# A change to a kernel

A Trainium2 kernel in raw Bass. Each change is traced through the code before it is run; then its result is given, and at the end why.

## The inputs

From the reference program:

~~~python
kernel_name = 'mk_gnn_resnorm_d4_gnn_r8_4827f5'
~~~

The reference program's inputs, by name, type and shape:

~~~text
x: float32 [1250, 768]
src: int32 [20000]
dst: int32 [20000]
edge_type_34: int32 [20000]
edge_weight1: float32 [20000, 1]
L0_gnn_W_ah: float32 [768, 768]
L0_gnn_b_ah: float32 [768]
L0_gnn_W0: float32 [768, 768]
L0_gnn_a_src0: float32 [4, 192]
L0_gnn_a_dst0: float32 [4, 192]
L0_gnn_b0: float32 [768]
L0_gnn_W1: float32 [768, 768]
L0_gnn_a_src1: float32 [4, 192]
L0_gnn_a_dst1: float32 [4, 192]
L0_gnn_b1: float32 [768]
L0_gnn_W2: float32 [768, 768]
L0_gnn_a_src2: float32 [4, 192]
L0_gnn_a_dst2: float32 [4, 192]
L0_gnn_b2: float32 [768]
L0_gnn_W_out: float32 [2304, 768]
L0_gnn_b_out: float32 [768]
L1_gnn_W: float32 [768, 768]
L1_gnn_b: float32 [768]
L2_gnn_W: float32 [64, 64]
L2_gnn_attn_l: float32 [1, 12, 64]
L2_gnn_attn_r: float32 [1, 12, 64]
L2_gnn_W_res: float32 [64, 64]
L3_gnn_W_rel: float32 [34, 768, 768]
L3_gnn_W_root: float32 [768, 768]
L3_gnn_b_rgcn: float32 [768]
L3_gnn_W_gcn: float32 [768, 768]
L3_gnn_b_gcn: float32 [768]
~~~

## The kernel

This version passes the check below. Parts that the changes do not touch are left out, as marked.

~~~python
from contextlib import ExitStack, contextmanager
import concourse.bass as bass
from concourse import mybir
F32 = mybir.dt.float32
F32R = mybir.dt.float32r
BF16 = mybir.dt.bfloat16
I32 = mybir.dt.int32
U16 = mybir.dt.uint16
ALU = mybir.AluOpType
ACT = mybir.ActivationFunctionType
AX = mybir.AxisListType.X
P = 128
N = 1250
NT = (N + P - 1) // P
NP = NT * P
D = 768
KC = D // P
HALF = D // 2
E = 20000
EP, ET = 125, 160
R = 34
RT = (E + R * (P - 1)) // P + 1
GT = 4
BG = (E + NT * (GT * P - 1)) // (GT * P)
BT = BG * GT
CW = NP + R
REC = 4
NONE = -1.0e30
# ... lines 29 to 31 left out
WORK = 5 * KC * D
WAYS = 8
class Steps:
    def __init__(self, eng, sem, carrier=None):
        self.eng, self.sem, self.base, self.k, self.carrier = eng, sem, 0, 0, carrier
# ... lines 37 to 40 left out
    def count(self, ins):
        ins.then_inc(self.sem, 1)
        self.k += 1
# ... lines 44 to 48 left out
    def loop(self, times, per):
        start = self.base + self.k
        with self.eng.Fori(0, times) as i:
            self.base, self.k = start + i * per, 0
            yield i
            assert self.k == per, (self.k, per)
        self.base, self.k = start + times * per, 0
def build(nc, a, out):
    ctx = ExitStack()
    with ctx:
        def sb(name, shape, dt=F32):
            return ctx.enter_context(nc.sbuf_tensor(name, shape, dt))
        def sem(name):
            return ctx.enter_context(nc.semaphore(name))
# ... lines 63 to 70 left out
        agg2_d = dram("agg2_d", (NP, D))
# ... lines 72 to 76 left out
        inv_d = dram("inv_d", (NP * R, 1))
        lrow_d = dram("lrow_d", (24 * NT, P))
        shift_d = dram("shift_d", (12, 3, NP), BF16)
        cnt = sb("cnt", [P, NT * NP], U16)
        ct = sb("ct", [P, NT * CW], U16)
        ident = sb("ident", [P, P])
        ones = sb("ones", [P, P])
# ... lines 84 to 90 left out
        dinv = sb("dinv", [P, NT])
# ... lines 92 to 94 left out
        with nc.sbuf_tensor("mask1", [P, NT * NP], BF16) as mask1, nc.sbuf_tensor("work", [P, WORK], F32) as work, \
             nc.sbuf_tensor("hbuf", [P, NT * (D + 12)], F32) as hbuf:
            pass
        with nc.sbuf_tensor("xsplit7", [P, 8 * D], F32R) as xsplit7:
# ... lines 99 to 104 left out
        ps = ctx.enter_context(nc.psum_tensor("ps", [P, 8, 512], F32))
        psf = ps[:, :, :].rearrange("p b n -> p (b n)")
        cnt3 = cnt[:, :].rearrange("p (j n) -> p j n", j=NT)
        mask1v = mask1[:, :].rearrange("p (j n) -> p j n", j=NT)
        ct3 = ct[:, :].rearrange("p (j n) -> p j n", j=NT)
        mask2v = ct[:, :].bitcast(BF16).rearrange("p (j n) -> p j n", j=NT)
        drec3 = drec[:, :].rearrange("p (k c) -> p k c", c=REC)
        class Carve:
            def __init__(self, region, size):
                self.region, self.size, self.at = region, size, 0
# ... lines 115 to 126 left out
        def meet(eng):
            meetings[eng] = meetings.get(eng, 0) + 1
            eng.drain().then_inc(met, 1)
            eng.wait_ge(met, 5 * meetings[eng])
# ... lines 131 to 135 left out
        class Dense:
            def __init__(self, name, rows, weights, w_at, rows_at, xt_at, bias=None, bias_at=None, beside=None, split=None, single=False, pieces=1):
                self.split = split
                self.single, self.pieces = single, pieces
                self.beside = beside
                self.rows, self.w, self.K = rows, weights, len(rows)
                self.w_at, self.rows_at, self.xt_at = w_at, rows_at, xt_at
                self.bias, self.bias_at = bias, bias_at
                self.pick = f"w_in{dense_counts['stages'] % 2}"
                dense_counts["stages"] += 1
                self.w_in, self.rows_in = dense_sems[self.pick], dense_sems["rows_in"]
                self.turned = dense_sems["turned"]
                self.taken = dense_sems["taken"]
                self.product = dense_sems["product"]
                self.emptied = dense_sems["emptied"]
                K, nw = self.K, 16 * (self.K * pieces + (bias is not None))
                self.b = dict(dense_counts)
                for key, more in ((self.pick, nw), ("rows_in", 16 * K * (NT // 2)), ("turned", K * (NT + 2)), ("taken", K * NT),
                                  ("product", NT + 2), ("emptied", NT + 2)):
                    dense_counts[key] += more
                self.all_turned = dense_counts["turned"]
                self.all_products = dense_counts["product"]
# ... lines 158 to 185 left out
            def multiply(self, pe):
# ... lines 187 to 192 left out
                def turn(i, u, r):
# ... lines 194 to 196 left out
                    if K > 1 and q >= 2:
                        pe.wait_ge(self.taken, self.b["taken"] + 2 * K * i + q - 1)
# ... lines 199 to 201 left out
                    last.then_inc(self.turned, 1)
                def times(i, u):
                    j = 2 * i + u
                    pe.wait_ge(self.taken, self.b["taken"] + K * (j + 1))
                    pe.wait_ge(self.emptied, self.b["emptied"] + j + 1)
# ... lines 207 to 240 left out
            def multiply_single(self, pe, between):
                pe.wait_ge(self.turned, self.b["turned"] + 0)
                pe.wait_ge(self.product, self.b["product"])
                pe.sem_inc(self.turned, 2)
                pe.sem_inc(self.product, 2)
                def turn(j):
# ... lines 247 to 250 left out
                    last.then_inc(self.turned, 1)
                def times(j):
                    pe.wait_ge(self.emptied, self.b["emptied"] + j + 2)
# ... lines 254 to 263 left out
                for j in range(NT):
                    pe.wait_ge(self.taken, self.b["taken"] + j + 1)
# ... lines 266 to 269 left out
            def take(self, act, i, u, col=None, step=None):
                K, j = self.K, 2 * i + u
                act.wait_ge(self.product, self.b["product"] + j + 1)
                for r in range(K):
                    q = K * u + r
                    act.wait_ge(self.turned, self.b["turned"] + 2 * K + 2 * K * i + q + 1)
# ... lines 276 to 288 left out
                    ins.then_inc(self.taken, 1)
# ... lines 290 to 296 left out
            def low_rows(self, v, i, u):
                _, _, xhi, xlo, (_, s_x), n = self.split
                v.wait_ge(self.taken, self.b["taken"] + 2 * i + u + 1)
# ... lines 300 to 318 left out
        class Norm:
            used = 0
            def __init__(self):
                self.var, self.root = norm_var, norm_root
                self.b = NT * Norm.used
                Norm.used += 1
            def vector(self, v, step, z, j):
# ... lines 326 to 331 left out
                v.tensor_scalar(small[:, 14:15], mv[:, 1:2], EPS_LN, None, ALU.add).then_inc(self.var, 1)
# ... lines 333 to 335 left out
            def scalar(self, act, j):
                act.wait_ge(self.var, self.b + j + 1)
                act.activation(small[:, 15:16], small[:, 14:15], ACT.Sqrt).then_inc(self.root, 1)
# ... lines 339 to 370 left out
        s_h = [sem(f"h_out{u}") for u in range(2)]
        s_recs = sem("records_in")
        W_AH = Dense("ah", [a["x"]], [a["L0_gnn_W_ah"]], w_slots[0], rows1, xt1, a["L0_gnn_b_ah"], brow1, single=True)
        W_H = [Dense(f"h{l}", [xa_d], [a[f"L0_gnn_W{l}"]], w_slots[(l + 1) % 2], rows1, xt1, single=(l == 2)) for l in range(3)]
# ... lines 375 to 382 left out
        s_vecs, s_hready, s_hread = sem("attention_vectors_in"), sem("h_tile_ready"), sem("h_tile_read")
        def sp_phase1(sp):
# ... lines 385 to 399 left out
            for l in range(3):
                if l:
                    sp.wait_ge(W_AH.product, (W_AH if l == 1 else W_H[0]).all_products)
                    W_H[l].load(sp)
                sp.wait_ge(W_AH.turned, (W_AH if l == 0 else W_H[l - 1]).all_turned)
                W_H[l].stream(sp)
        def act_phase1(act, step):
            act.sem_inc(W_AH.emptied, 2)
            for u in range(2):
                act.sem_inc(s_x1[u], 16)
                act.sem_inc(s_h[u], 16)
            def empty_x1(j, u, i):
# ... lines 412 to 414 left out
                act.sem_inc(W_AH.emptied, 1)
                act.dma_start(xa_d[bass.ds(j * P, P), :], outs1[:, u, 0:D]).then_inc(s_x1[u], 16)
# ... lines 417 to 423 left out
            for l in range(3):
                act.sem_inc(W_H[l].emptied, 2)
                def empty_h(j, u, i):
                    act.wait_ge(W_H[l].product, W_H[l].b["product"] + j + 3)
                    act.wait_ge(s_h[u], 16 * (i + 1) + 16 * l * (NT // 2))
                    act.wait_ge(s_hread, NT * l + j + 1)
# ... lines 430 to 433 left out
                    act.sem_inc(W_H[l].emptied, 1)
                    act.sem_inc(s_hready, 1)
                    act.dma_start(h_d[l][bass.ds(j * P, P), :], outs1[:, u, :]).then_inc(s_h[u], 16)
                W_H[l].take_and_empty(act, step.loop, 4, empty_h)
        WITH_TILE = 2
        def pe_phase1(pe):
            pe.wait_ge(s_const, 2)
            def offsets(j):
                if j == 1:
                    pe.wait_ge(s_rowsum, 1)
                    pe.matmul(ps[:, 4, HALF:HALF + R + NT], tri[0:EP, :], small[0:EP, 0:R + NT], start=True, stop=True)
                    pe.matmul(ps[:, 5, HALF:HALF + R + NT], ones[0:EP, :], small[0:EP, 0:R + NT], start=True, stop=True).then_inc(s_offs, 1)
            W_AH.multiply_single(pe, offsets)
            pe.wait_ge(s_offtaken, 1)
            for s in W_H[0:2]:
                s.multiply(pe)
            pe.sem_inc(s_ctp, 2)
            def counts(j):
# ... lines 452 to 462 stand in the diff
            src, dst, typ = (edges[:, k, :] for k in range(3))
            step(v.tensor_scalar(ibuf[:, 0, :], dst, 7, None, ALU.arith_shift_right))
# ... lines 465 to 519 left out
            v.sem_inc(s_hread, 2)
            def projected(l, j, u):
                v.wait_ge(s_hready, NT * l + j + 1)
                project(v, step, outs1[:, u, :].rearrange("p (h c) -> p h c", h=4)[:, :, 0:192], avecs[l], prod1, lr0[l], j, 4)
                v.sem_inc(s_hread, 1)
# ... lines 525 to 528 left out
            v.sem_inc(s_cta, 2)
            v.wait_ge(s_recs, 16)
            dve_compare(v, 0, 0)
            for j in range(NT):
                for k in range(WITH_TILE * j, WITH_TILE * (j + 1)):
                    dve_compare(v, k + 1, (k + 1) % 2)
                    dve_add(v, step, k)
                    if k == WITH_TILE * j:
                        projected(2, j, j % 2)
            k0 = WITH_TILE * NT
            pairs = (BG - 1 - k0) // 2
# ... lines 540 to 550 stand in the diff
            step(g.memset(ident[:, :], 0.0))
            step(g.affine_select(out=ident[:, :], in_=ident[:, :], compare_op=ALU.not_equal, fill=1.0,
                                 base=0, pattern=[[-1, P]], channel_multiplier=1))
            step(g.affine_select(out=tri[:, :], in_=ones[:, :], compare_op=ALU.is_gt, fill=0.0,
                                 base=0, pattern=[[1, P]], channel_multiplier=-1))
            step(g.iota(iota[:, :], [[1, NP]], base=0, channel_multiplier=0))
# ... lines 557 to 567 left out
            g.dma_start(drec[:, :], dstrec_d.rearrange("(p k) c -> p (k c)", p=P)).then_inc(s_recs, 16)
            scatter(g, 0)
            step(g.memset(relrec[:, 2 * RT:], 0))
            g.dma_start(relrec[:, 0:2 * RT], relrec_d.rearrange("(p k) c -> p (k c)", p=P)).then_inc(s_recs, 16)
            g.wait_ge(s_recs, 32)
        def scatter(g, which):
            before = 0 if which == 1 else 16 * (ET // WAYS)
            for t in range(ET):
                w = t % WAYS
                if before or t >= WAYS:
                    g.wait_ge(s_scat[w], before + 16 * (t // WAYS))
# ... lines 579 to 581 left out
            for w in range(WAYS):
                g.wait_ge(s_scat[w], before + 16 * (ET // WAYS))
        c2 = Carve(hbuf, NT * (D + 12))
        oh_t = c2(2 * GT * P, BF16).rearrange("p (u n) -> p u n", u=2 * GT)
        oh_s = c2(2 * GT * CW, BF16).rearrange("p (u n) -> p u n", u=2 * GT)
# ... lines 587 to 593 stand in the diff
                    group(2 * i + u, u)
            if BG % 2:
                group(BG - 1, 0)
        def dve_compare(v, k, u):
            v.wait_ge(s_ctp, k + 1)
            slots = slice(GT * u, GT * (u + 1))
            dr = drec3[:, bass.ds(GT * k, GT), :]
            v.tensor_tensor(oh_t[:, slots, :], iota[:, 0:P].unsqueeze(1).to_broadcast([P, GT, P]),
                            dr[:, :, 1].unsqueeze(2).to_broadcast([P, GT, P]), ALU.is_equal)
            v.tensor_tensor(oh_s[:, slots, NP:CW], iota[:, 0:R].unsqueeze(1).to_broadcast([P, GT, R]),
                            dr[:, :, 2].unsqueeze(2).to_broadcast([P, GT, R]), ALU.is_equal)
# ... lines 605 to 628 stand in the diff
        s_crow = sem("count_rows")
        s_row, s_rused, s_cout = sem("plain_rows"), sem("plain_rows_used"), sem("counts_copied")
        s_cturn = sem("counts_turned")
        s_inv = sem("inverse_counts")
        s_invd = sem("inverse_counts_stored")
        s_deg = sem("degrees")
        s_root = sem("degree_roots")
        def dve_phase3(v, step):
# ... lines 637 to 669 stand in the diff
                act.wait_ge(s_cturn, j + 1)
                act.wait_ge(s_rused, j + 1)
# ... lines 672 to 683 stand in the diff
                    turned(2 * i + u, u)
# ... lines 685 to 694 stand in the diff
            last.then_inc(att_sems[0][0], 1)
        def act_lr_rows(act, n, lrt):
            act.wait_ge(att_sems[0][0], n)
            act.activation(lrt[0:12 * NT, :], ps[0:12 * NT, 7, 0:2 * P], ACT.Copy).then_inc(att_sems[0][1], 1)
# ... lines 699 to 703 left out
        att_sems = ([sem(f"att_{n}") for n in ("columns_turned", "columns_copied", "rows_stored")],
                    *([sem(f"att_{n}{u}") for u in range(k)] for n, k in (("l_row_in", 2), ("r_row_in", 2), ("shift_row_in", 2),
                                                                         ("features_in", 3), ("head_stored", 2))),
# ... lines 707 to 716 stand in the diff
                self.b0 = 6 if self.narrow else 3
                self.tpb = NT // self.banks
                cv = Carve(work, WORK)
                self.Lb = [cv(N) for _ in range(2)]
                self.Rb = [cv(N)]
                self.lrt = cv(2 * P)
                self.Rb.append(cv(N))
                self.p = [cv(NP) for _ in range(3)]
                self.junk = cv(N)
                self.o = [cv(NT * C) for _ in range(2)]
                if self.narrow:
                    self.flat = cv(NP)[0:C + 1, :]
                    self.feat = lambda h, s: ft[:, s, h * (C + 1):(h + 1) * (C + 1)]
                else:
                    h5 = Carve(hbuf, NT * (D + 12))
                    self.slots = [h5(NT * (C + 1)).rearrange("p (j c) -> p j c", j=NT) for _ in range(3)]
                    self.feat = lambda h, s: self.slots[h % 3][:, s, :]
                self.l2, self.r4 = cv(24 * NT), cv(24 * NT)
                self.mh = [cv(NT) for _ in range(2)]
# ... lines 736 to 741 stand in the diff
                H, T = self.H, NT * self.H
                self.at = {"l_row": 8 * H, "r_row": 8 * H, "shift_row": 8 * H, "stored": 8 * H, "cols": 1, "max": T, "c": H, "c_out": 16 * H,
                           "relu": 3 * T, "add": 3 * T, "exp": 3 * T, "p": T, "agg": T, "free": 5 * H, "out": H}
                if not self.narrow:
                    self.at = {n: 0 for n in self.at}
                (self.rows, self.s_L, self.s_R, self.s_c_in, self.s_feat, self.s_stored, self.s_cols, self.s_max, self.s_c, self.s_c_out,
                 self.s_relu, self.s_add, self.s_exp, self.s_p, self.s_agg, self.s_free, self.s_out, self.s_flat, self.s_back,
# ... lines 749 to 755 stand in the diff
                        sp.wait_ge(self.s_max, self.at["max"] + NT * (h - 1))
                    sp.dma_start(self.Lb[h % 2], self.row(self.columns[h][0])).then_inc(self.s_L[h % 2], 16)
                def r_row(h):
                    if h >= 2:
                        sp.wait_ge(self.s_relu, self.at["relu"] + 3 * NT * (h - 1))
                    sp.dma_start(self.Rb[h % 2], self.row(self.columns[h][1])).then_inc(self.s_R[h % 2], 16)
                def features(h):
                    if self.narrow:
                        return
                    if h >= 3:
# ... lines 766 to 771 stand in the diff
                                 allow_slow_non_contiguous=True).then_inc(self.s_c_out, 16)
                    sp.wait_ge(self.s_c_out, self.at["c_out"] + 16 * (h + 1))
                    if h >= 2:
# ... lines 775 to 785 stand in the diff
                    if h + 3 < H:
                        l_row(h + 3)
                    if h + 1 < H:
                        r_row(h + 1)
                    if h + 2 < H:
                        features(h + 2)
                        shift(h + 2)
            def pool(self, g, beside=lambda h: None):
                C = self.C
                for h in range(self.H):
                    beside(h)
                    g.wait_ge(self.s_out, self.at["out"] + h + 1)
                    dram, h0 = self.outs[h]
                    g.dma_start(dram.rearrange("(j p) n -> p j n", p=P)[:, :, h0 * C:(h0 + 1) * C],
# ... lines 800 to 806 stand in the diff
                        return
                    h, j = divmod(t, NT)
                    if j == 0:
                        v.wait_ge(self.s_L[h % 2], self.at["l_row"] + 16 * (h // 2 + 1))
                    if t:
                        v.wait_ge(self.s_max, self.at["max"] + t)
                    step.carry()
                    v.tensor_tensor_reduce(self.junk, self.mask[:, j, 0:N], self.Lb[h % 2], 1.0, NONE, ALU.add, ALU.max,
                                           self.mh[h % 2][:, j:j + 1]).then_inc(self.s_max, 1)
                    if j == NT - 1:
                        shifts(h)
                def shifts(h):
# ... lines 819 to 826 left out
                    if h >= 2:
                        v.wait_ge(self.s_c_out, self.at["c_out"] + 16 * (h - 1))
# ... lines 829 to 832 left out
                    v.tensor_tensor(b[2], self.d, b[1], ALU.subtract).then_inc(self.s_c, 1)
                def weigh(q):
                    p = self.p[q % 3]
                    v.wait_ge(self.s_exp, self.at["exp"] + 3 * (q + 1))
                    v.scalar_tensor_tensor(p[:, 0:N], p[:, 0:N], 1.0, cnt3[:, q % NT, 0:N], ALU.min, ALU.mult).then_inc(self.s_p, 1)
                def evict(h):
# ... lines 839 to 849 left out
                    for b in range(self.banks):
                        ins = v.tensor_tensor(o[:, b], acc[:, b, :, 0:C], den[:, b].unsqueeze(2).to_broadcast([P, self.tpb, C]), ALU.mult)
                        ins.then_inc(self.s_free, 1)
                    v.wait_ge(self.s_free, self.at["free"] + self.banks * (h + 1))
                    v.sem_inc(self.s_out, 1)
                step.count(v.tensor_scalar(self.l2, lr[:, 0:24 * NT], SLOPE, None, ALU.mult))
# ... lines 856 to 869 stand in the diff
            def pe(self, pe):
                H, C = self.H, self.C
                def add(q):
# ... lines 873 to 875 left out
                    def piece(b, c0, c1):
                        if s == 0 and b == 0:
                            pe.wait_ge(self.s_c_in[h % 2], self.at["shift_row"] + 16 * (h // 2 + 1))
# ... lines 879 to 891 left out
                def total(q):
# ... lines 893 to 898 left out
                    if self.narrow:
                        for k, n0 in enumerate(range(0, NP, 512)):
                            n1 = min(NP, n0 + 512)
# ... lines 902 to 910 left out
                    for dt in range(NT):
# ... lines 912 to 914 left out
                        last = pe.matmul(ps[:, self.b0 + b, t * (C + 1):(t + 1) * (C + 1)], p[:, dt * P:(dt + 1) * P], self.feat(h, s),
                                         start=(s == 0 and t == 0), stop=(s == NT - 1), skip_group_check=True)
                        if dt == NT - 1:
# ... lines 918 to 927 stand in the diff
                for q in range(NT * H):
# ... lines 929 to 934 stand in the diff
                    if q >= NT * H:
                        return
                    h, s = divmod(q, NT)
                    c0, c1 = self.CUTS[b]
                    if s == 0 and b == 0:
                        act.wait_ge(self.s_R[h % 2], self.at["r_row"] + 16 * (h // 2 + 1))
# ... lines 941 to 943 left out
                    act.activation(ps[:, b, 0:c1 - c0], self.Rb[h % 2][:, c0:c1], ACT.Relu, bias=lr[:, col:col + 1]).then_inc(self.s_relu, 1)
                def exponent(q, b):
# ... lines 946 to 950 left out
                    act.wait_ge(self.s_add, self.at["add"] + 3 * q + b + 1)
                    act.activation(self.p[q % 3][:, c0:c1], ps[:, b, 0:c1 - c0], ACT.Exp, bias=self.l2[:, col:col + 1], scale=1.0 - SLOPE)\
                       .then_inc(self.s_exp, 1)
                def sums_out(h):
# ... lines 955 to 957 left out
                    for k, n0 in enumerate(range(0, NP, 512)):
                        n1 = min(NP, n0 + 512)
                        act.activation(self.flat[:, n0:n1], ps[0:self.C + 1, 3 + k, 0:n1 - n0], ACT.Copy).then_inc(self.s_flat, 1)
                act.wait_ge(self.s_primed, 6 if self.narrow else 3)
# ... lines 962 to 967 stand in the diff
                    relu(q + 1, 0)
                    exponent(q, 2)
                    relu(q + 1, 1)
                    relu(q + 1, 2)
                    if self.narrow and q >= NT and q % NT == 1:
# ... lines 973 to 979 stand in the diff
        def gather_inverses(g, first, last):
            for k in range(first, last):
                g.indirect_dma_start(out=invs[:, k:k + 1], out_offset=None, in_=inv_d,
                                     in_offset=bass.IndirectOffsetOnAxis(relrec[:, 2 * k + 1:2 * k + 2], 0)).then_inc(s_invs, 16)
        def store_tiles(g, step, ready, slots, dst, stored, before=0):
            def store(j, u):
                g.wait_ge(ready, before + j + 1)
                step.carry()
                n = tile_rows(j) if dst is out else P
                g.dma_start(dst[bass.ds(j * P, n), :], slots[0:n, u, :]).then_inc(stored[u], 16)
# ... lines 990 to 994 left out
            for u in range(2):
                g.wait_ge(stored[u], 8 * before + 16 * (NT // 2))
# ... lines 997 to 1047 left out
        def dve_wout(v, step):
            def split(l, c):
# ... lines 1050 to 1053 left out
                step(v.tensor_tensor(wsplit[:, at + KC * D:at + KC * D + D], w, wsplit[:, at:at + D].bitcast(F32), ALU.subtract))
                if c == KC - 1:
# ... lines 1056 to 1061 stand in the diff
                for j in range(2):
# ... lines 1063 to 1068 stand in the diff
                        split(l + 1, c)
                    if l == 0:
                        v.wait_ge(s_b4, 16 * NT)
                    v.wait_ge(d.product, d.b["product"] + j + 3)
                    step(v.tensor_tensor(halves(z), d.psum(j % 2), halves(z), ALU.add))
                    v.sem_inc(d.emptied, 1)
# ... lines 1075 to 1088 left out
        conv_sems = {n: sem("conv_" + n) for n in ("b_in", "g", "cols", "agg", "emptied", "ready", "w_split", "x_low", "g_high", "cols_low")}
        conv_sems.update(x_in=two("conv_x_in"), stored=two("conv_stored"))
        class Convolution:
            def __init__(self, turn, rows, weight, bias, x_dram, out_dram):
                self.bias, self.out_dram, self.n = bias, out_dram, turn
                whi, wlo, glo = (wsplit[:, 0:KC * D], wsplit[:, KC * D:2 * KC * D], wsplit[:, 2 * KC * D:2 * KC * D + NT * D])
                xhi, xlo = (xsplit[:, k * 2 * D:(k + 1) * 2 * D].rearrange("p (u n) -> p u n", u=2) for k in range(2))
                xp, wp = Carve(xplain[:, :], NT * NP // 2 - 4 * D), Carve(wplain[:, :], KC * D)
                self.dense = Dense("conv", [rows], [weight], work[:, 3 * KC * D:4 * KC * D].rearrange("p (c n) -> p c n", c=KC),
                                   xp(2 * D).rearrange("p (u r n) -> p u r n", u=2, r=1),
                                   xp(2 * D).rearrange("p (u c n) -> p u c n", u=2, c=KC),
                                   split=(whi, wlo, xhi, xlo, (conv_sems["w_split"], conv_sems["x_low"]), turn))
                self.col, self.col_lo = ([wsplit[:, (2 * k + u) * NP:(2 * k + u + 1) * NP].rearrange("p (s n) -> p s n", s=NT)
                                          for u in range(2)] for k in range(2))
                self.g, self.g_lo = hsplit[:, 0:NT * D], glo
                self.brow = wp(D)
                self.xs = wp(2 * D).rearrange("p (u n) -> p u n", u=2)
                self.z = wp(2 * D).rearrange("p (u n) -> p u n", u=2)
                self.s_ghi, self.s_collo = conv_sems["g_high"], conv_sems["cols_low"]
                self.x_dram = x_dram
                self.x_in, self.stored = conv_sems["x_in"], conv_sems["stored"]
                self.s_b_in, self.s_g, self.s_cols, self.s_ready = (conv_sems[n] for n in ("b_in", "g", "cols", "ready"))
                self.s_agg, self.s_emptied = conv_sems["agg"], conv_sems["emptied"]
                self.at = turn * NT
                self.at2 = turn * (NT + 2)
                self.norm = Norm()
            def sp(self, sp):
                self.dense.stream(sp)
                sp.dma_start(self.brow, self.bias.partition_broadcast(P)).then_inc(self.s_b_in, 16)
                with sp.Fori(0, NT // 2) as i:
                    for u in range(2):
                        j = 2 * i + u
                        sp.wait_ge(self.s_emptied, self.at2 + j + 1)
                        sp.dma_start(self.xs[:, u, :], self.x_dram[bass.ds(j * P, P), :]).then_inc(self.x_in[u], 16)
            def act(self, act, step):
# ... lines 1124 to 1129 left out
                def column(j, u):
                    act.wait_ge(self.s_agg, self.at2 + j + 1)
                    act.activation(self.col[u], cnt3[:, :, bass.ds(j * P, P)], ACT.Copy).then_inc(self.s_cols, 1)
# ... lines 1133 to 1156 left out
            def dve(self, v, step):
                v.sem_inc(self.dense.emptied, 2)
# ... lines 1159 to 1161 left out
                def low_g(j, u):
# ... lines 1163 to 1165 left out
                    v.sem_inc(d.emptied, 1)
# ... lines 1167 to 1175 left out
                def low_column(j, u):
                    v.wait_ge(self.s_cols, self.at + j + 1)
# ... lines 1178 to 1221 left out
        def sp_heads(sp):
# ... lines 1223 to 1228 left out
            with sp.Fori(0, NT // 2) as i:
                for u in range(2):
                    j = 2 * i + u
                    sp.wait_ge(s_turn5, j + 1)
                    sp.dma_start(rows5[:, u, :], x2_d[bass.ds(j * P, P), :]).then_inc(s_rows5[u], 16)
# ... lines 1234 to 1260 left out
        def act_heads(act, step):
# ... lines 1262 to 1264 left out
            with step.loop(NT // 2, 4) as i:
# ... lines 1266 to 1271 left out
                for u in range(2):
                    j = 2 * i + u
                    act.wait_ge(s_res5[u], 16 * (i + 1))
                    for hf in range(2):
                        act.wait_ge(s_prod5, 2 * j + hf + 3)
                        for b, n in ((0, 2), (1, 1)):
                            blocks = ps[:, 4 + 2 * hf + b, 0:n * 2 * P].rearrange("p (c k m) -> p c k m", k=2, m=P)
                            head = 6 * hf + 4 * b
                            act.activation(hbuf[:, bass.ds(j * (D + 12) + head * 65, 65 * 2 * n)].rearrange("p (c h m) -> p c h m", h=2, m=65)[:, :, :, 0:64],
                                           blocks[:, :, 0, :].rearrange("p c (h m) -> p c h m", h=2), ACT.Copy)
                            ins = act.activation(res5[:, u, head * 64:head * 64 + n * P].rearrange("p (c m) -> p c m", m=P),
                                                 blocks[:, :, 1, :], ACT.Copy)
                        step(ins)
                        act.sem_inc(s_free5, 1)
# ... lines 1286 to 1292 stand in the diff
                step.count(v.tensor_tensor(blk, blk, ident[:, :], op))
            step.wait()
# ... lines 1295 to 1299 left out
        def sp_join(sp):
            W_ROOT.load(sp)
            def parts(j, u, i):
                if not isinstance(i, int) or i:
                    sp.wait_ge(s_st6[u], 16 * i)
                for t, src in zip(in6, (agg2_d, res_d, x2_d)):
                    sp.dma_start(t[:, u, :], src[bass.ds(j * P, P), :]).then_inc(s_in6[u], 16)
# ... lines 1307 to 1347 left out
        def dve_rel(v, step):
            v.sem_inc(s_split7, 1)
            with step.loop(R // 2, 2 * KC) as i:
                for u in range(2):
# ... lines 1352 to 1355 left out
                    for c in range(KC):
# ... lines 1357 to 1359 left out
                        ins = v.tensor_tensor(wlo7[:, at:at + D], w, whi7[:, at:at + D].bitcast(F32), ALU.subtract)
                    ins.then_inc(s_split7, 1)
        def pool_rel(g, step):
# ... lines 1363 to 1371 left out
            g.wait_ge(W_ROOT.turned, W_ROOT.all_turned)
# ... lines 1373 to 1380 left out
        def pe_rel(pe):
# ... lines 1382 to 1384 left out
            def turn(u, gathers, k):
# ... lines 1386 to 1415 left out
        def act_rel(act, step):
# ... lines 1417 to 1419 left out
            def empty(j, u, i):
                act.wait_ge(W_ROOT.product, W_ROOT.b["product"] + j + 3)
                step(act.activation(halves(hbuf[:, bass.ds(j * D, D)]), W_ROOT.psum(u), ACT.Copy))
                act.sem_inc(W_ROOT.emptied, 1)
# ... lines 1424 to 1436 left out
            def store(k, u, stores):
# ... lines 1438 to 1442 left out
                act.dma_start(msg_d[bass.ds(k * P, P), :], msg7[:, u % 2, :]).then_inc(s_msgst[u % 2], 16)
# ... lines 1444 to 1482 left out
        def pe_sum(pe):
            def group(k, u, gathers):
# ... lines 1485 to 1487 left out
                pe.wait_ge(s_g8[u], 16 * GT * gathers)
# ... lines 1489 to 1500 left out
        def dve_sum(v, step):
            v.tensor_copy(rows8, drec3[:, :, 3]).then_inc(s_idx8, 1)
            def select(k, u):
                if not isinstance(k, int) or k >= 2:
                    v.wait_ge(s_sum8, k - 1)
                v.tensor_tensor(sel8[:, GT * u:GT * (u + 1), :], iota[:, 0:P].unsqueeze(1).to_broadcast([P, GT, P]),
                                drec3[:, bass.ds(GT * k, GT), 1].unsqueeze(2).to_broadcast([P, GT, P]), ALU.is_equal).then_inc(s_sel8, 1)
            def add(k, u):
# ... lines 1509 to 1529 left out
        block = ctx.enter_context(nc.Block())
        @block.sync
# ... lines 1532 to 1542 stand in the diff
            sp_wout(sp)
            meet(sp)
            conv1.sp(sp)
# ... lines 1546 to 1559 left out
            meet(sp)
        @block.tensor
# ... lines 1562 to 1568 stand in the diff
                d.multiply(pe)
            meet(pe)
            conv1.pe(pe)
            meet(pe)
# ... lines 1573 to 1578 stand in the diff
            meet(pe)
            pe_sum(pe)
# ... lines 1581 to 1584 left out
        @block.scalar
        def _(act):
# ... lines 1587 to 1593 stand in the diff
            meet(act)
            conv1.act(act, step)
# ... lines 1596 to 1598 left out
            act_lr_rows(act, 2, att2.lrt)
# ... lines 1600 to 1607 left out
        @block.vector
        def _(v):
# ... lines 1610 to 1617 stand in the diff
            conv1.dve(v, step)
            meet(v)
# ... lines 1620 to 1622 left out
            att2.dve(v, step)
            meet(v)
            self_loops(v, step, ALU.add)
            v.sem_inc(W_ROOT.emptied, 2)
# ... lines 1627 to 1633 left out
            meet(v)
        @block.gpsimd
# ... lines 1636 to 1642 stand in the diff
            pool_wout(g, step)
            meet(g)
# ... lines 1645 to 1678 left out
~~~

## The check

Each version is built for the chip and then run in the instruction-level simulator with its race detector on. The run must end, and the outputs must be finite and agree with the reference within bounds. A version can fail by a data race, a semaphore race, a deadlock, NaN or inf, wrong values, a read of memory that it has not written, or a refusal by the build. The simulator fills memory that was never written with NaN and refuses most reads of bytes that still belong to an earlier tile.

## Change 1, to the kernel above

~~~diff
--- before.py
+++ after.py
@@ -452,11 +452,16 @@
                 for k in range(WITH_TILE * j, WITH_TILE * (j + 1)):
                     pe_group(pe, k, k % 2)
             W_H[2].multiply_single(pe, counts)
-            with pe.Fori(0, (BG - WITH_TILE * NT) // 2) as i:
-                for u in range(2):
-                    pe_group(pe, 2 * i + WITH_TILE * NT + u, u)
-            for k in range(BG - (BG - WITH_TILE * NT) % 2, BG):
-                pe_group(pe, k, k % 2)
+            first = WITH_TILE * NT
+            pe_group(pe, first, 0)
+            pe.wait_ge(s_hread, 2 + 3 * NT)
+            pe_lr_rows(pe, 1)
+            pe.wait_ge(W_H[2].emptied, W_H[2].b["emptied"] + NT + 2)
+            with pe.Fori(0, (BG - 1 - first) // 2) as i:
+                for u in (1, 0):
+                    pe_group(pe, 2 * i + first + 2 - u, u, alternate=True)
+            for k in range(BG - (BG - 1 - first) % 2, BG):
+                pe_group(pe, k, k % 2, alternate=True)
         def dve_phase1(v, step):
             v.wait_ge(s_edges, 48)
             v.wait_ge(s_const, 2)
@@ -540,11 +545,11 @@
             with step.loop(pairs, 2) as i:
                 for u in range(2):
                     dve_compare(v, 2 * i + k0 + u + 1, 1 - u)
-                    dve_add(v, step, 2 * i + k0 + u)
+                    dve_add(v, step, 2 * i + k0 + u, u)
             for k in range(k0 + 2 * pairs, BG):
                 if k + 1 < BG:
                     dve_compare(v, k + 1, (k + 1) % 2)
-                dve_add(v, step, k)
+                dve_add(v, step, k, k % 2)
         def pool_phase1(g, step):
             step(g.memset(ones[:, :], 1.0))
             g.sem_inc(s_const, 1)
@@ -587,7 +592,7 @@
         s_oh = sem("onehots")
         s_ctp = sem("count_products")
         s_cta = sem("counts_added")
-        counted = psf[:, 4 * 512:4 * 512 + CW]
+        counted = [psf[:, b * 512:b * 512 + CW] for b in (4, 0)]
         def group_loop(fori, group):
             with fori(BG // 2) as i:
                 for u in range(2):
@@ -605,24 +610,27 @@
             for w in range(GT):
                 one = drec3[:, bass.ds(GT * k + w, 1), :].rearrange("p k c -> p (k c)")
                 v.tensor_scalar(oh_s[:, GT * u + w, 0:NP], iota[:, :], one[:, 0:1], None, ALU.is_equal).then_inc(s_oh, 1)
-        def dve_add(v, step, k):
+        def dve_add(v, step, k, u=0):
             if isinstance(k, int) and k == 0:
                 v.wait_ge(s_tables, 1)
             b = v.value_load(group_dst[0:1, bass.ds(k, 1)], min_val=0, max_val=NT - 1)
             v.wait_ge(s_ctp, k + 3)
             c = ct[:, bass.ds(b * CW, CW)]
-            step(v.tensor_tensor(c, counted, c, ALU.add))
+            step(v.tensor_tensor(c, counted[u], c, ALU.add))
             v.sem_inc(s_cta, 1)
-        def pe_group(pe, k, u):
-            pe.wait_ge(s_cta, k + 2)
+        def pe_group(pe, k, u, alternate=False):
+            pe.wait_ge(s_cta, k + (1 if alternate else 2))
+            sums = counted[u if alternate else 0]
             for w in range(GT):
                 pe.wait_ge(s_oh, GT * k + w + 1)
                 for n0 in range(0, CW, 512):
                     n1 = min(n0 + 512, CW)
-                    last = pe.matmul(counted[:, n0:n1], oh_t[:, GT * u + w, :], oh_s[:, GT * u + w, n0:n1],
+                    last = pe.matmul(sums[:, n0:n1], oh_t[:, GT * u + w, :], oh_s[:, GT * u + w, n0:n1],
                                      start=(w == 0), stop=(w == GT - 1))
             last.then_inc(s_ctp, 1)
         c3 = Carve(work, WORK)
+        c3(4 * KC * D)
+        turned_ps = [psf[:, 3 * 512 + u * NP:3 * 512 + (u + 1) * NP] for u in range(2)]
         crow = c3(2 * NP).rearrange("p (u n) -> p u n", u=2)
         deg = c3(NT)
         inv = c3(NT * R).rearrange("p (j r) -> p j r", j=NT)
@@ -637,33 +645,34 @@
             step(v.tensor_scalar(inv, ct3[:, :, NP:CW], 1.0, None, ALU.max))
             step(v.reciprocal(inv, inv))
             v.sem_inc(s_inv, 1)
+            step(v.tensor_reduce(deg, ct3[:, :, NP:CW], AX, ALU.add))
+            step(v.tensor_scalar(deg, deg, 1.0, None, ALU.add))
+            v.sem_inc(s_deg, 1)
             v.sem_inc(s_rused, 2)
-            with step.loop(NT // 2, 8) as i:
-                for u in range(2):
-                    j = 2 * i + u
-                    row, c = crow[:, u, :], ct[:, bass.ds(j * CW, NP)]
-                    v.wait_ge(s_row, j + 1)
-                    dg = crow[:, u, bass.ds(j * P, P)]
-                    step(v.tensor_tensor(dg, dg, ident[:, :], ALU.add))
-                    v.sem_inc(s_crow, 1)
-                    step.count(v.tensor_scalar(mask1[:, bass.ds(j * NP, NP)], row, 0.0, NONE, ALU.is_equal, ALU.mult))
-                    step.count(v.tensor_scalar(ct[:, bass.ds(j * CW, NP)].bitcast(BF16), c, 0.0, NONE, ALU.is_equal, ALU.mult))
-                    step(v.tensor_reduce(deg[:, bass.ds(j, 1)], row, AX, ALU.add))
-                    v.sem_inc(s_rused, 1)
-            v.sem_inc(s_deg, 1)
-            v.wait_ge(s_root, 1)
-            step(v.reciprocal(dinv[:, :], dinv[:, :]))
+        def dve_mask(v, step, j):
+            row = crow[:, j % 2, :]
+            v.wait_ge(s_row, j + 1)
+            dg = row[:, j * P:(j + 1) * P]
+            step(v.tensor_tensor(dg, dg, ident[:, :], ALU.add))
+            v.sem_inc(s_crow, 1)
+            step(v.tensor_scalar(mask1[:, j * NP:(j + 1) * NP], row, 0.0, NONE, ALU.is_equal, ALU.mult))
+            v.sem_inc(s_rused, 1)
+        def dve_mask2(v, step, j):
+            c = ct[:, j * CW:j * CW + NP]
+            step.count(v.tensor_scalar(c.bitcast(BF16), c, 0.0, NONE, ALU.is_equal, ALU.mult))
         def pe_phase3(pe):
             pe.sem_inc(s_cturn, 2)
-            pe.wait_ge(s_hread, 2 + 3 * NT)
-            pe_lr_rows(pe, 1)
+            pe.wait_ge(s_cta, 2 + BG)
+            att0.prime(pe)
             with pe.Fori(0, NT // 2) as i:
                 for u in range(2):
                     j = 2 * i + u
                     pe.wait_ge(s_crow, j + 1)
                     pe.wait_ge(s_cout, j + 1)
-                    for s in range(NT):
-                        last = pe.transpose(psf[:, u * 2048 + s * P:u * 2048 + (s + 1) * P], crow[:, u, s * P:(s + 1) * P], ident[:, :])
+                    for k, s in enumerate((0, 1, 2, 3, 4, 5, 6, 7, 8, 9) if u == 0 else (2, 3, 4, 5, 6, 7, 8, 9, 0, 1)):
+                        if k == 8:
+                            pe.wait_ge(s_cout, j + 2)
+                        last = pe.transpose(turned_ps[u][:, s * P:(s + 1) * P], crow[:, u, s * P:(s + 1) * P], ident[:, :])
                     last.then_inc(s_cturn, 1)
         def act_phase3(act):
             def row(j, u):
@@ -672,12 +681,14 @@
                 act.activation(crow[:, u, :], ct[:, bass.ds(j * CW, NP)], ACT.Copy).then_inc(s_row, 1)
             def turned(j, u):
                 act.wait_ge(s_cturn, j + 3)
-                act.activation(cnt3[:, :, bass.ds(j * P, P)], psf[:, u * 2048:u * 2048 + NP].rearrange("p (s n) -> p s n", n=P), ACT.Copy)\
+                act.activation(cnt3[:, :, bass.ds(j * P, P)], turned_ps[u].rearrange("p (s n) -> p s n", n=P), ACT.Copy)\
                    .then_inc(s_cout, 1)
             act.sem_inc(s_cout, 2)
             act_lr_rows(act, 1, att0.lrt)
             act.wait_ge(s_cta, 2 + BG)
             row(0, 0)
+            act.wait_ge(s_deg, 1)
+            act.activation(dinv[:, :], deg, ACT.Sqrt).then_inc(s_root, 1)
             with act.Fori(0, NT // 2 - 1) as i:
                 for u in range(2):
                     row(2 * i + u + 1, 1 - u)
@@ -685,10 +696,6 @@
             row(NT - 1, 1)
             turned(NT - 2, 0)
             turned(NT - 1, 1)
-            act.wait_ge(s_deg, 1)
-            act.activation(dinv[:, :], deg, ACT.Sqrt).then_inc(s_root, 1)
-            for u in range(2):
-                act.wait_ge(s_h[u], 16 * (3 * NT // 2 + 1))
         def pe_lr_rows(pe, n):
             for k in range(2):
                 last = pe.transpose(ps[0:12 * NT, 7, k * P:(k + 1) * P], lr[:, k * 12 * NT:(k + 1) * 12 * NT], ident[:, :])
@@ -707,10 +714,12 @@
                     *(sem(f"att_{n}") for n in (
                         "columns_ready", "maxima_taken", "shift_ready", "shift_stored", "relu_ready", "shift_added", "exp_ready",
                         "weights_ready", "summed", "sums_free", "head_ready", "sums_copied", "turned_back", "banks_primed")))
+        first_turned = [sem("att_first_shift_turned"), sem("att_first_shift_copied")]
         class Attention:
             H, CUTS = 12, [(0, 418), (418, 834), (834, N)]
-            AHEAD = NT
-            def __init__(self, C, mask, columns, outs, isolated):
+            AHEAD = 4
+            def __init__(self, turn, C, mask, columns, outs, isolated):
+                self.turn = turn
                 self.C, self.mask, self.columns, self.outs, self.isolated = C, mask, columns, outs, isolated
                 self.narrow = C < P
                 self.banks = 2 if self.narrow else 5
@@ -736,6 +745,8 @@
                 self.y, self.z, self.M, self.c, self.den = (cv(NT) for _ in range(5))
                 self.d = cv(NT)
                 self.ones3 = cv(P, BF16, 3)
+                self.ident = cv(P, BF16)
+                self.turned = cv(P, BF16, 3 * NT)
                 self.parts = [cv(3 * NT, BF16) for _ in range(2)]
                 self.crow = [cv(NP, BF16, 3) for _ in range(2)]
                 self.used = cv.at
@@ -749,7 +760,7 @@
                  self.s_primed) = att_sems
             def row(self, v):
                 return lrow_d[v:v + NT, :].rearrange("j p -> (j p)")[0:N].partition_broadcast(P)
-            def sp(self, sp):
+            def sp(self, sp, before=lambda: None):
                 H = self.H
                 def l_row(h):
                     if h >= 2:
@@ -766,6 +777,11 @@
                         sp.wait_ge(self.s_agg, self.at["agg"] + NT * (h - 2))
                     sp.dma_start(self.slots[h % 3], h_d[h // 4].rearrange("(j p) n -> p j n", p=P)[:, :, (h % 4) * 193:(h % 4 + 1) * 193])\
                       .then_inc(self.s_feat[h % 3], 16)
+                def first_shift():
+                    sp.wait_ge(first_turned[1], self.turn)
+                    sp.dma_start(shift_d[0].rearrange("t (j p) -> (t j) p", p=P), self.turned).then_inc(self.s_c_out, 16)
+                    sp.wait_ge(self.s_c_out, self.at["c_out"] + 16)
+                    sp.dma_start(self.crow[0], shift_d[0]).then_inc(self.s_c_in[0], 16)
                 def shift(h):
                     sp.wait_ge(self.s_c, self.at["c"] + h + 1)
                     sp.dma_start(shift_d[h].rearrange("t (j p) -> p t j", p=P), self.parts[h % 2].rearrange("p (t j) -> p t j", t=3),
@@ -775,11 +791,12 @@
                         sp.wait_ge(self.s_add, self.at["add"] + 3 * NT * (h - 1))
                     sp.dma_start(self.crow[h % 2], shift_d[h]).then_inc(self.s_c_in[h % 2], 16)
                 l_row(0)
+                r_row(0)
                 l_row(1)
-                r_row(0)
+                before()
                 features(0)
                 features(1)
-                shift(0)
+                first_shift()
                 l_row(2)
                 shift(1)
                 for h in range(H):
@@ -800,7 +817,7 @@
                                 self.o[h % 2].rearrange("p (j c) -> p j c", j=NT)).then_inc(self.s_stored[h % 2], 16)
                 for u in range(2):
                     g.wait_ge(self.s_stored[u], self.at["stored"] + 16 * (self.H // 2))
-            def dve(self, v, step):
+            def dve(self, v, step, before=lambda j: None):
                 H, C = self.H, self.C
                 def maximum(t):
                     if t >= NT * H:
@@ -856,14 +873,21 @@
                 step.count(v.tensor_scalar(self.r4, lr[:, 0:24 * NT], 0.25, None, ALU.mult))
                 for p in self.p:
                     step.count(v.memset(p[:, N:NP], 0.0))
+                step.count(v.tensor_copy(self.ident, ident[:, :]))
                 step(v.tensor_copy(self.ones3, ones[0:3, :]))
                 v.sem_inc(self.s_cols, 1)
                 for t in range(NT + self.AHEAD):
+                    if t < NT:
+                        before(t)
                     maximum(t)
+                taken = NT + self.AHEAD
                 late = 3 if self.narrow else 0
                 for q in range(NT * H):
                     weigh(q)
-                    maximum(q + NT + self.AHEAD)
+                    upto = min(taken + 2, q + 1 + 2 * NT)
+                    for t in range(taken, upto):
+                        maximum(t)
+                    taken = upto
                     if q >= NT and q % NT == late:
                         evict(q // NT - 1)
                 evict(H - 1)
@@ -918,10 +942,8 @@
                             last.then_inc(self.s_agg, 1)
                         if dt in (1, 4, 7):
                             adds[dt // 3]()
-                pe.wait_ge(self.s_cols, self.at["cols"] + 1)
-                for b in range(3):
-                    pe.matmul(ps[:, b, :], ones[0:1, :], ident[0:1, :].unsqueeze(1).to_broadcast([1, 4, P]), start=True, stop=True)\
-                      .then_inc(self.s_primed, 1)
+                pe.wait_ge(self.s_c, self.at["c"] + 1)
+                pe.transpose(ps[0:3 * NT, 7, 448:512].bitcast(BF16), self.parts[0], self.ident).then_inc(first_turned[0], 1)
                 for q in range(2):
                     for piece in add(q):
                         piece()
@@ -929,6 +951,10 @@
                     total(q)
                 if self.narrow:
                     turn_back(H - 1)
+            def prime(self, pe):
+                for b in range(3):
+                    pe.matmul(ps[:, b, :], ones[0:1, :], ident[0:1, :].unsqueeze(1).to_broadcast([1, 4, P]), start=True, stop=True)\
+                      .then_inc(self.s_primed, 1)
             def act(self, act):
                 H = self.H
                 def relu(q, b):
@@ -962,6 +988,8 @@
                 act.wait_ge(self.s_cols, self.at["cols"] + 1)
                 for b in range(3):
                     relu(0, b)
+                act.wait_ge(first_turned[0], self.turn)
+                act.activation(self.turned, ps[0:3 * NT, 7, 448:512].bitcast(BF16), ACT.Copy).then_inc(first_turned[1], 1)
                 for q in range(NT * H):
                     exponent(q, 0)
                     exponent(q, 1)
@@ -973,7 +1001,7 @@
                         sums_out(q // NT - 1)
                 if self.narrow:
                     sums_out(H - 1)
-        att0 = Attention(D // 4, mask1v, [((2 * l * 4 + h) * NT, ((2 * l + 1) * 4 + h) * NT) for l in range(3) for h in range(4)],
+        att0 = Attention(1, D // 4, mask1v, [((2 * l * 4 + h) * NT, ((2 * l + 1) * 4 + h) * NT) for l in range(3) for h in range(4)],
                          [(gat_d[l], h) for l in range(3) for h in range(4)], False)
         assert att0.used <= WORK - KC * D
         s_invs = sem("inverse_counts_gathered")
@@ -1056,6 +1084,8 @@
                     v.sem_inc(s_split4, 1)
             for c in range(KC):
                 split(0, c)
+            v.wait_ge(s_root, 1)
+            step(v.reciprocal(dinv[:, :], dinv[:, :]))
             for l in range(3):
                 d = W_OUT[l]
                 v.sem_inc(d.emptied, 2)
@@ -1063,6 +1093,8 @@
                     d.low_rows(v, j // 2, j % 2)
                 for j in range(NT):
                     z = z4[:, j, :]
+                    if l == 2:
+                        dve_mask2(v, step, j)
                     if l == 1 and j == 6:
                         v.wait_ge(W_OUT[0].product, W_OUT[0].all_products)
                     for c in {6: (0, 1), 7: (2, 3), 8: (4,), 9: (5,)}.get(j, ()) if l < 2 else ():
@@ -1286,7 +1318,7 @@
                     act.dma_start(res_d[bass.ds(j * P, P), :], res5[:, u, :]).then_inc(s_res5[u], 16)
             for u in range(2):
                 act.wait_ge(s_res5[u], 16 * (NT // 2 + 1))
-        att2 = Attention(D // 12, mask2v, [(h * NT, (12 + h) * NT) for h in range(12)], [(agg2_d, h) for h in range(12)], True)
+        att2 = Attention(2, D // 12, mask2v, [(h * NT, (12 + h) * NT) for h in range(12)], [(agg2_d, h) for h in range(12)], True)
         def self_loops(v, step, op):
             for j in range(NT):
                 blk = cnt3[:, j, j * P:(j + 1) * P]
@@ -1532,11 +1564,14 @@
         def _(sp):
             sp_phase1(sp)
             sp_lr_rows(sp, 1, att0.lrt)
-            sp.wait_ge(s_inv, 1)
-            sp.dma_start(inv_d.rearrange("(j p r) c -> p j (r c)", p=P, r=R), inv).then_inc(s_invd, 16)
+            def counts_stored():
+                sp.wait_ge(s_inv, 1)
+                sp.dma_start(inv_d.rearrange("(j p r) c -> p j (r c)", p=P, r=R), inv).then_inc(s_invd, 16)
+                sp.wait_ge(s_cta, 2 + BG)
+                for u in range(2):
+                    sp.wait_ge(s_h[u], 16 * (3 * NT // 2 + 1))
+            att0.sp(sp, counts_stored)
             sp.wait_ge(s_invd, 16)
-            meet(sp)
-            att0.sp(sp)
             for c in range(KC):
                 W_OUT[0].load_piece(sp, c)
             meet(sp)
@@ -1562,7 +1597,6 @@
         def _(pe):
             pe_phase1(pe)
             pe_phase3(pe)
-            meet(pe)
             att0.pe(pe)
             meet(pe)
             for d in W_OUT:
@@ -1573,6 +1607,7 @@
             pe_heads(pe)
             meet(pe)
             pe_lr_rows(pe, 2)
+            att2.prime(pe)
             att2.pe(pe)
             meet(pe)
             pe_rel(pe)
@@ -1587,7 +1622,6 @@
             step = Steps(act, act_step)
             act_phase1(act, step)
             act_phase3(act)
-            meet(act)
             att0.act(act)
             meet(act)
             act_wout(act, step)
@@ -1610,8 +1644,10 @@
             step = Steps(v, dve_step, dve_carrier)
             dve_phase1(v, step)
             dve_phase3(v, step)
-            meet(v)
-            att0.dve(v, step)
+            v.wait_ge(s_recs, 32)
+            for u in range(2):
+                v.wait_ge(s_h[u], 16 * (3 * NT // 2 + 1))
+            att0.dve(v, step, lambda j: dve_mask(v, step, j))
             meet(v)
             dve_wout(v, step)
             meet(v)
@@ -1636,7 +1672,7 @@
         def _(g):
             step = Steps(g, pool_step, pool_carrier)
             pool_phase1(g, step)
-            meet(g)
+            g.wait_ge(s_invd, 16)
             att0.pool(g, lambda h: gather_inverses(g, 16 * h, min(RT, 16 * (h + 1))))
             g.wait_ge(s_invs, 16 * RT)
             meet(g)
~~~

### Trace

1. Hunks in order.
 - pe_phase1: group 20 alone, then `pe_lr_rows(pe, 1)`, a wait on `W_H[2].emptied`, and the rest alternating.
 - dve_phase1, `dve_add`, `pe_group`, `counted`: two sum areas, banks 4-6 and 0-2.
 - `c3`: `crow`, `deg`, `inv` move past 4*KC*D of `work`. `turned_ps` starts at bank 3.
 - dve_phase3: degrees come from the relation columns; the mask loop becomes `dve_mask` and `dve_mask2`.
 - pe_phase3, act_phase3: early `prime`, new PSUM areas, a `s_cout` wait at k == 8, earlier root, `s_h` waits moved.
 - Attention: `turn`, `AHEAD = 4`, `ident`, `turned`, `first_shift` through bank 7, reordered rows, two maxima per `weigh`.
 - dve_wout: the reciprocal of `dinv` and `dve_mask2`.
 - Blocks: the `meet` between phase 3 and att0 is gone on all five engines.

2. Alternating counts. BG = 25110 // 512 = 49 and first = 20. PE runs 20 (u=0), then 21 (u=1), 22 (u=0), up to 47 and 48; the tail range(49, 49) is empty. DVE adds 20 with `counted[0]`, 21 with `counted[1]`, 34 with `counted[0]`, and 48 with 48 % 2 = 0. Areas agree. For k = 22 the wait `s_cta >= 23` means 2 + 21 adds, numbers 0 to 20, so area 0 is free. For k = 21, `s_cta >= 22` means adds through 19, and area 1 has no earlier count. One-hot slots: `dve_compare(v, k, u)` waits `s_ctp >= k + 1`, which covers products through k-2. Closed.

3. Are banks 0-2 free of W_H[2] at k = 21? ACT gives 2 + 10 on `emptied`, and PE waits for b + NT + 2 = b + 12. The `taken` waits inside `multiply_single` cover the turned tiles. Closed.

4. Can `pe.wait_ge(s_hread, 2 + 3 * NT)` hang? The last `projected(2, 9, 1)` runs at k = 18, before adds 19 and 20, and needs only ACT's `s_hready`. DVE then needs group 20, already issued ahead of the wait. No cycle.

5. Space in `work`: 18432 + 2560 + 10 + 340 = 21342 of 23040 words. Att0 is asserted at or below 18432, so `crow` and `inv` do not meet its buffers. Features land in hbuf, over the one-hots, only after `before()` waits `s_cta >= 2 + BG`. Closed.

6. The PSUM areas: u = 0 covers columns 1536-2815, banks 3, 4 and the first half of 5. u = 1 covers 2816-4095, the second half of 5, then 6 and 7. `s_cout` starts at 2. At tile j PE waits j+1, so `turned(j-2)` is finished. The bank-5 blocks are issued at k = 8 and 9, after `s_cout >= j + 2`, so `turned(j-1)` has finished reading. For j = 0 the value 2 is met at the start; for j = 5, seven; for j = 9, eleven. The shared bank is guarded inside the loop. `prime` uses banks 0-2 after every add. Closed.

7. The mask pipeline: `row(0, 0)` needs the initial 2s; DVE mask(0) needs `s_row >= 1`. DVE raises `s_deg` before it, so ACT's root passes. SP's `l_row(0)`, `r_row(0)` and `l_row(1)` need no mask. For t = 9 mask(9) needs `s_row >= 10`, raised by `row(NT - 1, 1)`. No deadlock.

8. Later maxima: fourteen are taken first, then two per weigh: 14-15, 16-17, 18-19. So `s_c` reaches 2 after weigh(2), and weigh needs only shift 0. `l_row(2)` needs `s_max >= 10`. The flow continues.

9. The first shift: `pe.transpose(ps[0:3 * NT, 7, 448:512].bitcast(BF16), self.parts[0], self.ident)`. Input and output are bf16, 128 elements in 64 words, unit step from a word boundary; the Trainium skill's PSUM page says such transpose pairs land properly. `turned` is [30, 128] and matches the DRAM view (t j) p. Values are fine.

10. Who used those bytes last? Bank 7, columns 448-511, is flat 4032-4095, which lies in `turned_ps[1]` at s = 9 (3968-4095). ACT's `turned(NT - 1, 1)` reads it, on partitions including 0-29. Is that read finished before PE writes? PE's last `s_cout` wait in the loop, j = 9 and k = 8, is for 11, that is `turned(8)`. `turned(9)` raises `s_cout` to 12. Nothing printed on PE waits for 12.

11. The other possible chain is `pe.wait_ge(self.s_c, self.at["c"] + 1)`. `s_c` comes from DVE's `shifts(0)`, after mask(9) and maximum(9). Mask(9) waits `s_row >= 10`, raised by `row(NT - 1, 1)`, which ACT issues before `turned(NT - 2, 0)` and `turned(NT - 1, 1)`. Mask(9) also raises `s_crow` to 10, which releases the very transposes that `turned(9)` later reads. So DVE's road to `s_c` branches off before ACT's read. Maximum waits on `s_L` and `s_max`; SP's rows come from lrt and `lrow_d`, with no `s_cout`. Some lines of `shifts` are left out, but the printed ones wait only on `s_c_out` for h >= 2. Formerly the removed `meet(act)` and `meet(pe)` put every `turned` before att0.

12. Does ACT order help? ACT issues `turned(9)`, then relu(0, b), then waits `first_turned[0]`; that wait follows PE's write and cannot hold it back. The PSUM page of the Trainium skill asks for a guard by bank and quadrant between TensorE writes and ScalarE reads, since a clash is an error. Here bytes, bank and quadrant coincide without a guard.

13. Other bank-7 neighbours: ACT's copy for lr rows precedes `row(1, 1)` on ACT's strict FIFO queue, and PE's u = 1 transposes follow its `s_row`. Att0's totals in bank 7 need `s_p`, behind exp, behind ACT's copy of the shift. In att2 the shift transpose follows rows made from ACT's own copy. These close.

14. `dve_mask2` rewrites `ct` at l == 2, far after the last `row` and behind a `meet`. `dinv` is inverted after `s_root`. `inv` is read by the store, and Pool waits `s_invd >= 16` before gathering. These close.

15. The one open fault is PE's first-shift transpose against ACT's `turned(9)` read in bank 7. DVE's path through a mask, a maximum and the shift is probably slower than one ACT copy, so values may come out right, but no printed semaphore orders the two. The forecast is a data race in PSUM.

Verdict before the run: it fails with a data race (chance of passing: 19 in 100).

### Result

The version failed with a data race.

~~~text
PsumBankConflict: PSUM bank conflict (core 0): PE WRITE(ps) and the earlier Activation READ(ps) both use PSUM bank 7, partitions 0-31, and nothing orders them: the earlier instruction is Activation instruction #174 and engine PE is only synchronized with Activation instructions through #173.
Prior Instruction I-8964 : ACT Activation wait:S[counts_turned]>=12 out=[dt.uint16@cnt_set+1152:[[12800, 128], [1280, 10], [1, 128]]] in=[dt.float32@ps_set+2816:[[4096, 128], [1, 1280]], 0, 1, 0] func=ActivationFunctionType.Copy  update:S[counts_copied]++1
Current Instruction I-2016 :  PE Matmult wait:S[att_shift_ready]>=1 out=[dt.bfloat16@ps_set+8064:[[8192, 30], [1, 128]]] in=[dt.bfloat16@work_set+29620:[[46080, 128], [1, 128]], dt.bfloat16@work_set+29876:[[46080, 128], [1, 30]]] start_tensor_calc=True stop_tensor_calc=True is_transpose=True tile_size=(128, 32) tile_position=(0, 0)  update:S[att_first_shift_turned]++1
~~~

## Trying a fix

Steps 10, 11 and 15 found this fault: PE's I-2016 writes bank 7 after only `att_shift_ready` >= 1, while Activation #174 (I-8964), `turned(9)`, may still read it and PE knows Activation through #173. PE must wait for the `counts_copied` increment to 2 + NT = 12.

~~~diff
--- before.py
+++ after.py
@@ -675,4 +675,5 @@
                         last = pe.transpose(turned_ps[u][:, s * P:(s + 1) * P], crow[:, u, s * P:(s + 1) * P], ident[:, :])
                     last.then_inc(s_cturn, 1)
+            pe.wait_ge(s_cout, 2 + NT)
         def act_phase3(act):
             def row(j, u):
~~~

`s_cout` starts at 2 and gains one per `turned`, so 12 marks the end of ACT's last read before `att0.pe` begins. No cycle arises: `turned(9)` needs only `s_cturn` >= 12, which PE has raised by then. The wait adds no space and no increment. The remaining risk is a second race hidden by the first, since the removed `meet` ordered many SBUF buffers and some of their lines are left out; the printed chains appear to cover them. Chance of passing: 82 in 100.

The patched version passed the check.

The run confirms that the wait for 12 closes the race and that no second fault which the check detects lay behind it; the patched version was not run on a chip. The patch cures the fault and keeps the change whole. `att0.pe` opens with the `s_c` wait and the transpose, so the new wait holds back no PE work that could have come before that transpose. Directly before that transpose would serve as well.

## Why change 1 failed

The rule that decides the case is on the Trainium skill's PSUM page: accesses by two engines to one bank and quadrant need a semaphore between them. By that page, when the two overlap on a chip, it raises a `PSUM_COLLISION` error and the colliding read mostly gets wrong data; no chip run is shown here.

The starting kernel had no first-shift transpose, and its `meet(act)` and `meet(pe)` put ACT's phase-3 reads before PE's att0.

The trace in hindsight. The forecast was right, for the right cause. Steps 10 and 11 decided it, and both hold: the first found the missing count, and the second excluded the `s_c` path. Step 11 rested partly on left-out lines of `shifts`; the message settles that doubt, since PE knew of ACT only through #173. Step 13 rested on left-out lines too, and the patched version bears its closing out in the simulator. Step 15's "probably slower" is a guess about timing that no run shows. The trace named no second fault, and the run of the patched version showed none.

To carry over. When a barrier between phases is removed or a TensorE write is added, check that some chain of waits orders that write after every earlier ScalarE or VectorE access to the same PSUM bank and quadrant. Count whether the chain covers the final access, not only the one before it.
